# A change to a kernel

A Trainium2 kernel in raw Bass. Each change is traced through the code before it is run; then its result is given, and at the end why.

## The inputs

From the reference program:

~~~python
kernel_name = 'mk_gnn_preln_d4_gnn_r16_606a63'
~~~

The reference program's inputs, by name, type and shape:

~~~text
x: float32 [3125, 64]
src: int32 [100000]
dst: int32 [100000]
edge_type_8: int32 [100000]
edge_weight: float32 [100000]
edge_weight_n2: float32 [100000]
L0_gnn_W: float32 [64, 64]
L0_gnn_b: float32 [64]
L0_gnn_deg_coeff: float32 [2]
L0_gnn_coeff_param: float32 [3]
L0_gnn_scale_param: float32 [1]
L1_gnn_W_self: float32 [64, 64]
L1_gnn_b_self: float32 [64]
L1_gnn_W: float32 [8, 64, 64]
L1_gnn_att_src: float32 [8, 64]
L1_gnn_att_dst: float32 [8, 64]
L1_gnn_bias: float32 [8, 64]
L2_gnn_We1: float32 [128, 128]
L2_gnn_be1: float32 [128]
L2_gnn_We2: float32 [128, 1]
L2_gnn_be2: float32 [1]
L2_gnn_Wn1: float32 [192, 128]
L2_gnn_bn1: float32 [128]
L2_gnn_Wn2: float32 [128, 64]
L2_gnn_bn2: float32 [64]
L3_gnn_W_l: float32 [64, 256]
L3_gnn_b_l: float32 [256]
L3_gnn_W_r: float32 [64, 256]
L3_gnn_b_r: float32 [256]
L3_gnn_att: float32 [4, 64]
L3_gnn_bias_gat: float32 [64]
L3_gnn_gamma1: float32 [64]
L3_gnn_beta1: float32 [64]
L3_gnn_W1: float32 [64, 256]
L3_gnn_b1: float32 [256]
L3_gnn_W2: float32 [256, 64]
L3_gnn_b2: float32 [64]
L3_gnn_gamma2: float32 [64]
L3_gnn_beta2: float32 [64]
~~~

## The kernel

This version passes the check below. Parts that the changes do not touch are left out, as marked.

~~~python
from contextlib import ExitStack
import concourse.bass as bass
from concourse import mybir
ALU = mybir.AluOpType
ACT = mybir.ActivationFunctionType
AX = mybir.AxisListType
F32 = mybir.dt.float32
I32 = mybir.dt.int32
BF16 = mybir.dt.bfloat16
P = 128
N = 3125
NT = 25
NP = P * NT
NV = N // NT
E = 100000
K = 8
T = 784
EP = P * T
EL = E - (P - 1) * T
NG = T // K
LOOPS = NG // 2
D = 64
R = 8
H = 4
HD = H * D
HID = 128
FF = 256
NB = 5
NBATCH = NT // NB
# ... lines 30 to 34 left out
GW, NW = W // K, T // W
# ... lines 36 to 41 left out
FILL = [NT, NT + 1] + list(range(NT)) + list(range(NT + 2, NT + T // PB))
EARLY = 4
LATE = (22, 23)
ORDER = sorted(range(NT + T // PB), key=lambda t: (t + 1) / NT if t < NT else (t - NT + 1) / (T // PB))
UNITS = T // 4
W2 = HID + D
W3 = HD + H
# ... lines 49 to 56 stand in the diff
    def __init__(self, engine):
        self.engine, self.count = engine, {}
    def done(self, instruction, semaphore):
        self.count[semaphore.name] = self.count.get(semaphore.name, 0) + 1
        instruction.then_inc(semaphore, 1)
        self.engine.wait_ge(semaphore, self.count[semaphore.name])
class Beats:
    def __init__(self, engine, semaphore, each):
        self.engine, self.semaphore, self.each, self.g, self.k = engine, semaphore, each, 0, each
    def group(self, g):
        assert self.k == self.each, (self.semaphore.name, self.k)
        self.g, self.k = g, 0
    def add(self, instruction):
        instruction.then_inc(self.semaphore, 1)
        self.k += 1
    def wait(self, back=0):
        value = self.g * self.each + (self.k - back)
        if not isinstance(value, int) or value > 0:
            self.engine.wait_ge(self.semaphore, value)
    def done(self, instruction):
        self.add(instruction)
        self.wait()
# ... lines 79 to 84 left out
def quads(engine, body, apart=0):
    for g in range(6):
        body(g, g % 4, (g // 4, g // 2))
    with engine.Fori(0, (NG - 6 - apart) // 4) as i:
        for u in range(4):
            body(i * 4 + (6 + u), (6 + u) % 4, (i + (6 + u) // 4, i * 2 + (6 + u) // 2))
    for g in range(NG - apart, NG):
        body(g, g % 4, (g // 4, g // 2))
# ... lines 93 to 102 left out
def gnn_program(nc, x, src, dst, etype, adj_v, deg_v, w0, b0, deg_coeff, coeff_param, scale_param,
# ... lines 104 to 106 left out
    with ExitStack() as ctx:
        def sb(name, shape, dt=F32):
            return ctx.enter_context(nc.sbuf_tensor(name, shape, dt))
        def sem(name):
            return ctx.enter_context(nc.semaphore(name))
# ... lines 112 to 115 left out
        tab2, tab3 = dram("tab2", [NP, W2]), dram("tab3", [NP, W3])
        put1 = dram("put1", [EP + NP, 2 * R])
        put2, put3 = dram("put2", [EP + NP, HID]), dram("put3", [EP + NP, W3])
        rows1, rows2, rows3 = dram("rows1", [NP, 2 * R]), dram("rows2", [NP, HID]), dram("rows3", [NP, W3])
        spill1, spill3 = dram("spill1", [EP, D]), dram("spill3", [EP, HD])
# ... lines 121 to 123 left out
        meta = sb("meta", [P, NG, M_W], I32)
        ring = sb("ring", [P, GW, M_W], I32)
# ... lines 126 to 128 left out
        ns = sb("ns", [P, T])
# ... lines 130 to 133 left out
        score_sb = sb("score", [P, NP])
        hst_c = score_sb[:, 0:NB * D].rearrange("p (j c) -> p j c", c=D)
        hT_c = score_sb[:, NB * D:NB * D + BC].rearrange("p (j n) -> p j n", n=P)
        score = score_sb[:, 0:H * T].rearrange("p (h t) -> p h t", t=T)
# ... lines 138 to 145 left out
        xn, hn, agg = (sb(n, [P, NT, D]) for n in ("xn", "hn", "agg"))
# ... lines 147 to 174 left out
        arena = sb("arena", [P, AREA])
        psum = ctx.enter_context(nc.psum_tensor("psum", [P, 8, 512], F32))
        def area(at, *shape):
            n = 1
            for s in shape:
                n *= s
            assert at + n <= AREA
            v = arena[:, at:at + n]
            if len(shape) == 2:
                v = v.rearrange("p (a b) -> p a b", b=shape[1])
            if len(shape) == 3:
                v = v.rearrange("p (a b c) -> p a b c", b=shape[1], c=shape[2])
            return v
# ... lines 188 to 191 left out
        def bank(b, n=1):
            return psum[:, b:b + n, :].rearrange("p a b -> p (a b)")
        names = [("b0", D, b0), ("b_self", D, b_self), ("bias_rel", R * D, bias_rel), ("be1", HID, be1),
                 ("we2", HID, we2), ("bn2", D, bn2), ("b_l", HD, b_l), ("b_r", HD, b_r), ("att", HD, att),
# ... lines 196 to 213 left out
        words0 = arena[:, 26200:26200 + NG * 2 * K].bitcast(I32).rearrange("p (g w) -> p g w", w=2 * K)
        due_late = arena[0:1, 25200:25200 + GW * P].bitcast(I32).rearrange("o (u p) -> o u p", p=P)
        words0f = area(26200, NG, 2 * K)
# ... lines 217 to 232 left out
        hn_all = hn[:, :, :].rearrange("p i c -> p (i c)")
        piece_rows = hn_all[:, 0:PIECES * P].rearrange("p (w a c) -> p w a c", a=2, c=D)
        total0 = agg[:, :, :].rearrange("p i c -> p (i c)")
        g1, ds = quad(25200, D), area(12600, T, 2 * R)
        alpha1 = score[:, 0, :]
# ... lines 238 to 243 left out
        agg_all = agg[:, :, :].rearrange("p i c -> p (i c)")
# ... lines 245 to 254 left out
        red1 = area(4700, NB, D)
        tb2 = area(0, NB, W2)
        bn_rows = area(1000, NT, HID)
        g2, z2, hold2 = quad(0, W2), quad(6200, HID), area(10300, HID)
        pr2, e2, m2, st2 = area(10500, K, HID), area(11600, 4, K), pair(11700, D), pair(12800, 2 * D)
        agg2 = area(17100, NT, 2 * D)
        mst2, mT2, hidT2 = area(20300, NB, 2 * D), area(21000, BC), area(21700, BC)
# ... lines 262 to 268 stand in the diff
        hid3 = area(1700, 2, BC)
        red3 = area(3100, NB, D)
        bnv = area(3500, 6, D)
        x_in, blocks_in, edges_in, params_in = sem("x_in"), sem("blocks_in"), sem("edges_in"), sem("params_in")
        zero0_out, zero_out, zero3_out = sem("zero0_out"), sem("zero_out"), sem("zero3_out")
        cleared = [sem(f"cleared{s}") for s in range(4)]
        ends_in, fill_due_set = sem("ends_in"), sem("fill_due_set")
# ... lines 276 to 281 left out
        got = [sem(f"got{s}") for s in range(4)]
        kept = [sem(f"kept{s}") for s in range(4)]
# ... lines 284 to 290 left out
        rows_up = sem("rows_up")
        result_out = sem("result_out")
        padded, zeroed, consts = sem("padded"), sem("zeroed"), sem("consts")
        vec, turns = sem("vec"), sem("turns")
# ... lines 295 to 299 left out
        mixed_a, taken_a = sem("mixed_a"), sem("taken_a")
# ... lines 301 to 306 left out
        blocks_set, columns_up, spread0, alike_set, gained, taken0, apart = (
            sem(n) for n in ("blocks_set", "columns_up", "spread0", "alike_set", "gained", "taken0", "apart"))
        squared, norms_up, piece_up, piece_set, turned0, due_set = (
            sem(n) for n in ("squared", "norms_up", "piece_up", "piece_set", "turned0", "due_set"))
        similar, signs, bent, weighted, work0, summed0, sums_taken = (
            sem(n) for n in ("similar", "signs", "bent", "weighted", "work0", "summed0", "sums_taken"))
        made1, filled1, weights_set = sem("made1"), sem("filled1"), sem("weights_set")
# ... lines 314 to 320 stand in the diff
        soft_in, soft_exp = sem("soft_in"), sem("soft_exp")
        c_tail, c_turn, c_scan, c_back, c_in = (sem(n) for n in ("c_tail", "c_turn", "c_scan", "c_back", "c_in"))
        result_set = sem("result_set")
        ZEROS = 7 + 2 * NW
        def need(engine, semaphore, value):
            if not isinstance(value, int) or value > 0:
                engine.wait_ge(semaphore, value)
        def groups_at(s):
            return (NG - s + 3) // 4
        def after(n, s):
            return {1: 0, "2": 1, "3a": 2, 3: 3}[n] * groups_at(s) - (0 if n == 1 else 1)
        def last1(g):
            return isinstance(g, int) and g >= NG - 4
        def past(n, s):
            return {"1a": 0, "2": 1, "3a": 2}[n] * groups_at(s)
        def late(j, n):
            return not isinstance(j, int) or j >= n
        def before_of(g, s, uses, back=1):
            if isinstance(g, int):
                return (g - back) // 4, (g - back) // 2
            return uses[0] - (1 if s < back else 0), uses[1] - (back + 1 - s % 2) // 2
# ... lines 342 to 367 left out
        def group_rows(table, g, groups=1):
            return table[0:EP, :].rearrange(by_edge, t=T)[:, bass.ds(g * K, groups * K), :]
        def states_before(n, s):
            return groups_at(s) * (n if s % 2 == 0 else min(n, 2))
        def clear(engine, table, count, width, semaphore):
            engine.dma_start(table.rearrange("p (n w) -> p n w", w=width),
                             over(zero[:, 0:width].unsqueeze(1), P, count, width)).then_inc(semaphore, 16)
        def clear_columns(engine, table, at, columns, parts, semaphore):
            engine.dma_start(table[0:EP, :].rearrange(by_edge, t=T)[:, bass.ds(at, columns), :].rearrange("p t c -> p (t c)").rearrange("p (n w) -> p n w", n=parts),
                             over(zero[:, 0:columns * table.shape[1] // parts].unsqueeze(1), P, parts, columns * table.shape[1] // parts)).then_inc(semaphore, 16)
# ... lines 378 to 381 left out
        def last_block_load(engine, tile, array):
# ... lines 383 to 386 left out
            engine.dma_start(tile[rest:rest + 1, (PIECES - 1) * P:(PIECES - 1) * P + E % P], array[whole + rest * P:E].unsqueeze(0)).then_inc(blocks_in, 16)
        block = ctx.enter_context(nc.Block())
        @block.sync
        def _(sp):
# ... lines 391 to 395 left out
            with nc.allow_non_contiguous_dma(reason="the last edge of each early window"):
                sp.dma_start(ends_w[0:1, :], dst[W * P - 1:EARLY * W * P:W * P].unsqueeze(0)).then_inc(ends_in, 16)
            def edge_load(tile, array):
                for lo, hi in ((0, SPREAD), (SPREAD, P - 1)):
                    sp.dma_start(tile[lo:hi, 0:T], array[lo * T:hi * T].rearrange("(p t) -> p t", t=T)).then_inc(edges_in, 16)
                sp.dma_start(tile[P - 1:P, 0:EL], array[EP - T:E].unsqueeze(0)).then_inc(edges_in, 16)
            def edge_loads():
                sp.wait_ge(padded, 8)
                edge_load(ints[:, 1:T + 1], dst)
                with nc.allow_non_contiguous_dma(reason="one neighbour of each partition's edges"):
                    sp.dma_start(ints[1:P, 0:1], dst[T - 1::T].unsqueeze(1)).then_inc(edges_in, 16)
                    sp.dma_start(ints[0:P - 1, T + 1:T + 2], dst[T::T].unsqueeze(1)).then_inc(edges_in, 16)
# ... lines 408 to 422 left out
            def ring_load(n, g, s, *used):
                for semaphore, value in used:
                    need(sp, semaphore, value)
                sp.dma_start(ring[:, s, :], meta[:, bass.ds(g, 1), :].rearrange("p a w -> p (a w)")).then_inc(ring_in[s], 16)
            def clear_window(w):
                clear_columns(sp, put1, w * W, W, 1, zero_out)
                clear_columns(sp, put2, w * W, W, GW, zero_out)
# ... lines 430 to 462 left out
            def spill1a(g, s, use):
                sp.wait_ge(got[s], use * 16 * K + 16 * K)
                sp.dma_start(group_rows(spill1, g), g1[:, s, :, :]).then_inc(kept[s], 16)
            def load1a(g, s, uses):
                if late(g, 4):
                    ring_load("1a", g, s, (got[s], uses[0] * 16 * K))
                if late(g, 3) and not last1(g - 3):
                    spill1a(g - 3, (s - 3) % 4, before_of(g, s, uses, 3)[0])
            quads(sp, load1a, apart=4)
            def table2(b):
                sp.wait_ge(taken, 15 + b + 1)
                sp.wait_ge(rows_up, b + 1)
                sp.sem_inc(turns, 1)
                sp.dma_start(tab2.rearrange(by_node, i=NT)[:, bass.ds(b * NB, NB), :], tb2).then_inc(tab_out, 16)
                at = bass.ds(b * NB, NB)
                sp.dma_start(rows2.rearrange(by_node, i=NT)[:, at, :], bn_rows[:, at, :]).then_inc(rows_out, 16)
            for b in range(NBATCH):
# ... lines 480 to 496 stand in the diff
                sp.wait_ge(taken_a, 10 + 3 * b + 3)
                sp.wait_ge(rows_up, NBATCH + 2 * b + 2)
                sp.sem_inc(turns, 1)
                sp.dma_start(tab3.rearrange(by_node, i=NT)[:, bass.ds(b * NB, NB), :], tb3[:, bass.ds(b * NB, NB), :]).then_inc(tab_out, 16)
                at = bass.ds(b * NB, NB)
                sp.dma_start(rows3.rearrange(by_node, i=NT)[:, at, :], xr_rows[:, at, :]).then_inc(rows_out, 16)
            for b in range(NBATCH):
                table3(b)
# ... lines 505 to 511 stand in the diff
                    sp.wait_ge(made3b, g - 3)
                sp.dma_start(gc3[:, s, :, :], group_rows(spill3, g)).then_inc(loaded[s], 16)
            for s in range(4):
                sp.wait_ge(kept[s], 16 * (2 * groups_at(s) - 1))
            sp.wait_ge(scored, NG)
            quads(sp, load3c)
# ... lines 518 to 522 left out
        def _(pool):
# ... lines 524 to 526 left out
            tally.done(pool.affine_select(out=ident[:, :], in_=ident[:, :], compare_op=ALU.not_equal, fill=1.0, base=0,
                                          pattern=[[-1, P]], channel_multiplier=1), consts)
            tally.done(pool.affine_select(out=lower[:, :], in_=ones[:, :], compare_op=ALU.is_gt, fill=0.0, base=0,
                                          pattern=[[-1, P]], channel_multiplier=1), consts)
            tally.done(pool.affine_select(out=upper[:, :], in_=ones[:, :], compare_op=ALU.is_gt, fill=0.0, base=0,
                                          pattern=[[1, P]], channel_multiplier=-1), consts)
            tally.done(pool.affine_select(out=valid[:, :], in_=ones[:, :], compare_op=ALU.is_ge, fill=0.0, base=NV - 1,
# ... lines 534 to 547 left out
            def ready(*waits):
                for semaphore, value in waits:
                    need(pool, semaphore, value)
                pool.sem_inc(turns, 1)
            def put(n, table, rows, batch=None):
                for i in range(NT) if batch is None else range(batch * NB, batch * NB + NB):
                    pool.indirect_dma_start(out=table[:, :], out_offset=bass.IndirectOffsetOnAxis(ap=zidx[:, i:i + 1], axis=0),
                                            in_=rows[:, i, :], in_offset=None).then_inc(put_out, 16)
            def hold(n, table, rows, index=dst0[:, 0:1]):
                pool.indirect_dma_start(out=rows, out_offset=None, in_=table[:, :],
                                        in_offset=bass.IndirectOffsetOnAxis(ap=index, axis=0)).then_inc(hold_in, 16)
            def gather(n, table, rows, word, h):
                for k in range(K):
# ... lines 561 to 566 stand in the diff
                pool.indirect_dma_start(out=rows, out_offset=None, in_=table[:, :], in_offset=last).then_inc(open_moved, 16)
                ready((ended, use))
                pool.indirect_dma_start(out=table[:, :], out_offset=last, in_=rows, in_offset=None).then_inc(open_moved, 16)
                ready((open_moved, 32 * n))
            def collect_batches(table, index, rows, landed, batches=range(NBATCH)):
                for i in range(batches[0] * NB, batches[-1] * NB + NB):
                    pool.indirect_dma_start(out=rows[:, i, :], out_offset=None, in_=table[:, :],
                                            in_offset=bass.IndirectOffsetOnAxis(ap=index[:, i:i + 1], axis=0)).then_inc(landed[i // NB], 16)
            def collect(n, table, index, rows, before=None):
                for i in range(NT):
                    if before is not None and i and i % NB == 0:
                        ready((agg_in, 16 * (before + i)))
                    pool.indirect_dma_start(out=rows[:, i, :], out_offset=None, in_=table[:, :],
                                            in_offset=bass.IndirectOffsetOnAxis(ap=index[:, i:i + 1], axis=0)).then_inc(agg_in, 16)
            def add0(w):
                if w:
                    ready((apart, w * 2 + 2 * GW + 2))
                for u in range(GW):
                    if w == 0:
                        ready((apart, u * 2 + 3))
# ... lines 587 to 589 left out
                    for k in range(K):
                        pool.indirect_dma_start(out=weights0[:, :], out_offset=bass.IndirectOffsetOnAxis(ap=words0[:, g, k:k + 1], axis=0),
                                                in_=words0f[:, g, K + k:K + k + 1], in_offset=None).then_inc(added[u], 16)
# ... lines 593 to 610 left out
            def gather1(g, s, uses):
                ready((ring_in[s], uses[0] * 16 + 16), *(((kept[s], uses[0] * 16),) if late(g, 4) else ()))
                gather("1a", tab1, g1, M_REL, s)
            quads(pool, gather1)
# ... lines 615 to 618 left out
            collect_batches(state1, eidx, agg, arrived)
            for b in range(NBATCH):
                ready((rows_up, b + 1), (taken, 15 + b + 1))
                put(2, put2, bn_rows, b)
            ready((rows_out, 16 * (1 + NBATCH)), (tab_out, 16 * (1 + 2 * NBATCH)), (put_out, 16 * 2 * NT))
            hold(2, rows2, hold2)
            def gather2(g, s, uses):
                ready((ring_in[s], (uses[0] + past("2", s)) * 16 + 16),
                      *(((summed2, g - 3), (made2, g - 3)) if not isinstance(g, int) or g >= 4 else ()))
                gather("2", tab2, g2, M_SRC, s)
            quads(pool, gather2)
            whole_segments(2, state2, 2, open_sum[:, 0:2 * D])
            collect_batches(state2, eidx, agg2, arrived)
            for b in range(NBATCH):
                ready((taken_a, 10 + 3 * b + 3), (rows_up, NBATCH + 2 * b + 2), *(((zero3_out, 16 * NG),) if b == 0 else ()))
                put(3, put3, xr_rows, b)
            ready((rows_out, 16 * (1 + 2 * NBATCH)), (tab_out, 16 * (1 + 3 * NBATCH)), (put_out, 16 * 3 * NT))
# ... lines 636 to 643 stand in the diff
                ready((loaded[s], uses[0] * 16 + 16 * (1 + after(3, s))), *(((heads3, g - 1),) if late(g, 2) else ()))
                for k in range(KD, K):
                    message = pool.tensor_tensor(y3[:, s % 2, k, :].rearrange("p (h c) -> p h c", c=D),
                                                 gc3[:, s, k, 0:HD].rearrange("p (h c) -> p h c", c=D),
                                                 over(score[:, :, bass.ds(g * K, K)][:, :, k:k + 1], P, H, D), ALU.mult)
                message.then_inc(made3b, 1)
            quads(pool, messages3)
            whole_segments(3, state3, 4, open_sum[:, 0:D])
            collect(3, state3, eidx, agg)
        PARAMS = 16 * (7 + 5 + len(row_loads) + 5)
        @block.scalar
        def _(act):
# ... lines 656 to 670 left out
            for table in (state1, state2, state3):
                act.dma_start(table[EP:EP + P, :], zero[:, 0:table.shape[1]]).then_inc(zero_out, 16)
                act.dma_start(table[EP + P:, :], zero[0:1, 0:table.shape[1]]).then_inc(zero_out, 16)
# ... lines 674 to 687 left out
            with nc.allow_non_contiguous_dma(reason="bias columns"):
                act.dma_start(colb[:, 0:1], bn1.unsqueeze(1)).then_inc(params_in, 16)
                act.dma_start(colb[:, 1:3], b_f1.rearrange("(a p) -> p a", a=2)).then_inc(params_in, 16)
                for half in range(2):
                    act.dma_start(colb[half * D:(half + 1) * D, 3:4], b0.unsqueeze(1)).then_inc(params_in, 16)
# ... lines 693 to 695 left out
            def deviation_of(use, b):
                act.wait_ge(root_in, use + 1)
                at = bass.ds(b * NB, NB)
                act.activation(lnv[:, 2, at], lnv[:, 1, at], ACT.Sqrt, bias=sc[:, 13:14], scale=1.0 / D).then_inc(root_out, 1)
            def lift(s, b, read=None):
                act.wait_ge(turned, 5 * s + b + 1)
                if read is None or isinstance(b, int) and b == 0:
# ... lines 703 to 730 left out
            def pick1(u, h):
# ... lines 732 to 734 left out
                if late(u, 2):
# ... lines 736 to 747 left out
            def load1c(g, s, uses):
                act.wait_ge(kept[s], uses[0] * 16 + 16)
# ... lines 750 to 752 left out
            def messages1(g, s, use, again):
                rows = g1 if last1(g) else gc1
                if last1(g):
                    act.wait_ge(got[s], 16 * K * groups_at(s))
                else:
                    act.wait_ge(loaded[s], use * 16 + 16)
                if again:
                    act.wait_ge(filled1, (g - 3) * K + 1)
                    act.wait_ge(states_out[s], use * 16)
# ... lines 762 to 782 left out
            def keep_states(use, work, run, table, rows, g, s, uses):
# ... lines 784 to 787 left out
                act.dma_start(group_rows(table, g, 2), rows[:, s:s + 2, :, :].rearrange("p a k d -> p (a k) d")).then_inc(states_out[s], 16)
            def pass_sums(use, work, run, reset, table, rows):
                def marks_and_states(g, s, uses):
# ... lines 791 to 795 left out
                    act.activation(reset[:, s:s + 2, :, 1:K], over(marks.unsqueeze(2), P, 2, D, K - 1), ACT.Copy).then_inc(resets, 1)
                    if late(g, 2):
                        keep_states(use, work, run, table, rows, g - 2, (s - 2) % 4, before_of(g, s, uses, 2))
                act.wait_ge(weights_set, use + 1)
# ... lines 800 to 802 left out
            def ends2(b):
# ... lines 804 to 807 left out
                act.activation(tb2[:, 2:4, 0:HID], halves[:, :, 0:HID], ACT.Copy).then_inc(rows_up, 1)
# ... lines 809 to 842 left out
            def rows3_of(b):
                for n, j in enumerate(ACT3):
# ... lines 845 to 847 left out
                    act.activation(xr_rows[:, i, 0:HD], sides[:, HD:2 * HD], ACT.Copy).then_inc(rows_up, 1)
# ... lines 849 to 861 left out
            def keep3a(g, s, uses):
                act.wait_ge(got[s], (uses[0] + past("3a", s)) * 16 * K + 16 * K)
                act.dma_start(group_rows(spill3, g), g3[:, s, :, 0:HD]).then_inc(kept[s], 16)
            quads(act, keep3a)
            for s in range(4):
                act.wait_ge(kept[s], 16 * (2 * groups_at(s) - 1))
            for r in range(H):
                act.wait_ge(soft_in, 3 + r + 1)
                act.activation(score[:, r, :], score[:, r, :], ACT.Exp).then_inc(soft_exp, 1)
# ... lines 871 to 883 left out
        def _(pe):
            pe.wait_ge(consts, 8)
            def turn_blocks(first, last, use):
                for n, rows in ((0, keyt), (1, baset)):
                    pe.wait_ge(blocks_set, use * 2 + n + 1)
# ... lines 889 to 892 left out
            pe.wait_ge(apart, 1)
# ... lines 894 to 915 left out
            pe.wait_ge(apart, 2 * GW + 2)
# ... lines 917 to 941 left out
            def spread(column, b, at):
                return pe.matmul(bank(b)[:, at:at + P], lhsT=over(column, P, P), rhs=ident[:, :], start=True, stop=True)
            def carry(use, tail, width):
                pe.wait_ge(c_tail, use + 1)
                pe.transpose(bank(0)[0:width, 0:P], tail, ident[:, :]).then_inc(c_turn, 1)
                pe.wait_ge(c_scan, use + 1)
# ... lines 948 to 981 left out
            spread(flags[:, 0:1], 2, 0).then_inc(spread_up, 1)
            spread(flags[:, 1:2], 2, P).then_inc(spread_up, 1)
# ... lines 984 to 1044 left out
            def sift1(u, h):
                pe.wait_ge(hot1, u + 1)
                if late(u, 2):
# ... lines 1048 to 1053 left out
            def source_scores(u, h):
                spread1_of(u, h)
                if late(u, 1):
# ... lines 1057 to 1063 left out
            carry(4, y1[:, (NG - 1) % 4, K - 1, :], D)
            pe.wait_ge(c_in, 5)
            products(2, lambda b: mix(2, b, wrel_all, wself_full[:, :]))
            def mix2(b):
                need(pe, rows_up, b)
                mix(3, b, we1_full[:, :, :].rearrange("d a f -> d (a f)"), cut=False)
            products(3, mix2)
            pe.wait_ge(rows_up, NBATCH)
            pe.wait_ge(taken, 4 * NBATCH)
            def add_up(n, rows_of, banks, per_bank, width, g, s, uses, filled, steps, used, each, reads, summed):
                pe.wait_ge(got[s], (uses[0] + past(n, s)) * 16 * K + 16 * K)
                pe.wait_ge(filled, g * steps + K)
                if not isinstance(g, int) or g >= 2:
                    pe.wait_ge(used, (g - 2) * each + reads)
                for j in range(banks):
                    columns = slice(j * per_bank, (j + 1) * per_bank)
                    place = bank(s % 2 * banks + j).rearrange("p (k c) -> p k c", c=width)
                    pe.matmul(place, lhsT=ident[:, :], rhs=rows_of[0][:, s, columns, 0:width], start=True, stop=False)
                    mm = pe.matmul(place, lhsT=ident[:, :], rhs=rows_of[1][:, s, columns, 0:width], start=False, stop=True)
                mm.then_inc(summed, 1)
            quads(pe, lambda g, s, uses: add_up("2", (g2, z2), 2, 4, HID, g, s, uses, filled2, K, work2, 2, 1, summed2))
# ... lines 1085 to 1114 left out
            def mix3(b):
                pe.wait_ge(lifted, place(5, b) + 1)
                for j in range(NB):
                    if j == 4:
                        pe.wait_ge(taken, 20 + min(b + 2, NBATCH))
                        for i in range(NB):
                            pe.matmul(bank(3)[:, NB * D + i * 2 * H:NB * D + (i + 1) * 2 * H], lhsT=hT_c[:, i, :],
                                      rhs=wla_full[:, :, :].rearrange("d a h -> d (a h)"), start=True, stop=True)
                    if j in (0, 4):
                        pe.wait_ge(rows_up, NBATCH + 2 * b + (j == 4))
# ... lines 1125 to 1131 left out
                if b < NBATCH - 1:
                    turn2(b + 1)
                if b:
                    mix3(b - 1)
                if b < NBATCH - 1:
                    mlp2(b + 1)
                turn_from(place(5, b), hst_c)
# ... lines 1139 to 1145 stand in the diff
            carry(9, heads[:, 0:H], H)
            def head_sum(g, s, uses):
                h = s % 2
                pe.wait_ge(made3, g * KD + KD)
                pe.wait_ge(made3b, g + 1)
                if not isinstance(g, int) or g >= 2:
                    pe.wait_ge(work3c, (g - 1) * 2)
                for head in range(H):
                    mm = pe.matmul(bank(h).rearrange("p (c k) -> p k c", k=K), lhsT=ident[:, :],
                                   rhs=y3[:, h, :, head * D:(head + 1) * D], start=(head == 0), stop=(head == H - 1))
                mm.then_inc(heads3, 1)
            quads(pe, head_sum)
            carry(10, run3[:, (NG - 1) % 4, :, K - 1], D)
# ... lines 1159 to 1185 left out
        def _(dve):
            tally = Tally(dve)
            def step(instruction):
                tally.done(instruction, vec)
            def spread(ap, *shape):
                return ap.to_broadcast(list(shape))
            dve.memset(zero[:, :], 0.0).then_inc(zeroed, 1)
            for tile, value in ((dst_b[:, (PIECES - 1) * P:], N - 1), (src_b[:, (PIECES - 1) * P:], N)):
                dve.memset(tile, value).then_inc(padded, 1)
            for tile in (adj_b, deg_b):
                dve.memset(tile[:, (PIECES - 1) * P:], 0.0).then_inc(padded, 1)
            for tile, value in ((ints[:, 0:T + 1], N), (ints[:, T + 1:T + 2], -1), (srci, N), (typei, 0)):
                dve.memset(tile, value).then_inc(padded, 1)
# ... lines 1199 to 1214 left out
            def keys_of(first, last):
# ... lines 1216 to 1224 left out
                step(dve.tensor_tensor(far, dst_at, spread(dstf[:, at, 0:1], PB, n, P), ALU.is_equal))
                step(dve.tensor_tensor(dst_at, rows_at, spread(piece_row[0:PB, at].unsqueeze(2), PB, n, P), ALU.subtract))
# ... lines 1227 to 1233 left out
            def columns(tile, n, use, *ranges):
                dve.wait_ge(columns_up, use * 2 + n + 1)
# ... lines 1236 to 1267 left out
            def take_gains(u, h):
                dve.wait_ge(gained, u + 1)
                dve.tensor_reduce(gain[:, bass.ds(u * 4, 4)], bank(2 + h)[:, 0:12].rearrange("p (k a) -> p k a", a=3), AX.X, ALU.add).then_inc(taken0, 1)
            def merge(first, batch, groups, units_done):
                dve.wait_ge(alike_set, units_done)
                dve.scalar_tensor_tensor(out=later[:, batch], in0=later[:, batch], scalar=1.0, in1=trash[:, batch], op0=ALU.min, op1=ALU.mult).then_inc(apart, 1)
                dve.wait_ge(taken0, units_done)
                dve.wait_ge(apart, first + 1)
                dve.tensor_tensor(words0f[:, groups, K:2 * K], by_group(base[:, batch]), by_group(gain[:, batch]), ALU.add)
                dve.tensor_tensor(words0[:, groups, 0:K], by_group(key[:, batch]), by_group(later[:, batch]), ALU.subtract).then_inc(apart, 1)
# ... lines 1278 to 1352 left out
            def norm_batch(use, b, squares_of=None):
# ... lines 1354 to 1362 left out
                dve.wait_ge(root_out, use + 1)
# ... lines 1364 to 1377 left out
            def nodes0(b):
# ... lines 1379 to 1381 left out
                dve.tensor_tensor(wh[:, bass.ds(b * NB, NB), :], bank(0)[:, 0:NB * D].rearrange("p (j c) -> p j c", c=D),
                                  spread(row["b0"].unsqueeze(1), P, NB, D), ALU.add).then_inc(taken, 1)
# ... lines 1384 to 1391 left out
            deg, cum, end, first_edge, has, at = (nodev[:, k, :] for k in range(6))
# ... lines 1393 to 1399 left out
            def one_hot(i, h, first):
# ... lines 1401 to 1403 left out
                for hots, place, width in ((hot_p, pn, P), (hot_i, im, NT)):
                    dve.tensor_tensor(hots[:, h * K:h * K + K, :], spread(ladder[:, 0:width].unsqueeze(1), P, K, width),
                                      spread(place[:, bass.ds(g * K, K)].unsqueeze(2), P, K, width), ALU.is_equal).then_inc(hot, 1)
# ... lines 1407 to 1409 left out
            dve.wait_ge(tallied, 1 + NG)
# ... lines 1411 to 1429 left out
            def mark(marks, g, k):
                return marks[:, bass.ds(g * K, K)][:, k:k + 1]
            def fill(beats, rows, first, g, s, k):
                if k == 0:
                    beats.group(g)
                beats.wait()
                before = rows[:, s, k - 1, :] if k else first if isinstance(g, int) and g == 0 else rows[:, (s - 1) % 4, K - 1, :]
                beats.add(dve.scalar_tensor_tensor(out=rows[:, s, k, :], in0=before, scalar=mark(ns, g, k), in1=rows[:, s, k, :],
                                                   op0=ALU.mult, op1=ALU.add))
            dve.wait_ge(turned0, 2)
            ends, group, rounds = cT[0:1, 0:P], cin[0:1, :], open_sum[0:1, :]
# ... lines 1441 to 1587 left out
            def over_partitions(use, source, width, op):
# ... lines 1589 to 1595 left out
                dve.wait_ge(c_turn, use + 1)
# ... lines 1597 to 1602 left out
                dve.wait_ge(c_back, use + 1)
# ... lines 1604 to 1659 left out
            def sum_in(beats, run, values, g, s):
                beats.group(g)
                beats.wait()
                before = zero[:, 0:D] if isinstance(g, int) and g == 0 else run[:, (s - 1) % 4, :, K - 1]
                beats.add(dve.scalar_tensor_tensor(out=values[:, :, 0], in0=before, scalar=mark(ns, g, 0), in1=values[:, :, 0],
                                                   op0=ALU.mult, op1=ALU.add))
            def sum_up(use, beats, run, reset, values, g, s, uses):
# ... lines 1667 to 1669 left out
                beats.wait()
# ... lines 1671 to 1679 left out
            dve.wait_ge(filled1, NG * K)
# ... lines 1681 to 1717 left out
            def nodes2(b):
# ... lines 1719 to 1721 left out
                beats2t.wait()
# ... lines 1723 to 1728 left out
                beats2t.wait()
# ... lines 1730 to 1740 left out
            def relu2(g, h):
                beats2.group(g)
                beats2.wait()
                dve.wait_ge(summed2, g + 1)
                beats2.add(dve.scalar_tensor_tensor(out=pr2, in0=bank(2 * h, 2).rearrange("p (k c) -> p k c", c=HID), scalar=0.0,
                                                    in1=spread(row["we2"].unsqueeze(1), P, K, HID), op0=ALU.max, op1=ALU.mult))
            def reduce2(g, h):
                beats2.wait()
                need(dve, gate2, g - 1 if not isinstance(g, int) else max(g - 1, 0))
                beats2.add(dve.tensor_reduce(e2[:, h, :], pr2, AX.X, ALU.add))
            def sum2(g, s, uses, k):
                h = s % 2
                if k == 0:
                    scans2.group(g)
                    dve.wait_ge(made2, g + 1)
                    if late(g, 2):
                        before = (s - 2) % 4
                        dve.wait_ge(states_out[before], (before_of(g, s, uses, 2)[0] + (1 + states_before(1, before))) * 16)
                start = isinstance(g, int) and g == 0 and k == 0
                prior = st2[:, h, k - 1, :] if k else st2[:, 1 - h, K - 1, :]
                scans2.wait(1 if k else 0)
                scans2.add(dve.scalar_tensor_tensor(out=st2[:, h, k, 0:D], in0=zero[:, 0:D] if start else prior[:, 0:D],
                                                    scalar=mark(ns, g, k), in1=m2[:, h, k, :],
                                                    op0=ALU.mult, op1=ALU.add))
                scans2.wait(1)
                scans2.add(dve.scalar_tensor_tensor(out=st2[:, h, k, D:2 * D], in0=lowest[:, :] if start else prior[:, D:2 * D],
                                                    scalar=mark(neg, g, k), in1=m2[:, h, k, :],
                                                    op0=ALU.add, op1=ALU.max))
            def edges2(g, s, uses):
                dve.wait_ge(loaded[s], uses[0] * 16 + 16 * (1 + after("2", s)))
                for k in range(K):
                    fill(fills2, z2, hold2, g, s, k)
                    if late(g, 2) and k == 1:
                        relu2(g - 2, s % 2)
                    if late(g, 2) and k == 3:
                        reduce2(g - 2, s % 2)
                    if late(g, 3):
                        sum2(g - 3, (s - 3) % 4, before_of(g, s, uses, 3), k)
            quads(dve, edges2)
            for g in range(NG - 3, NG):
                if g > NG - 3:
# ... lines 1782 to 1785 left out
            dve.wait_ge(scan2, NG * 2 * K)
# ... lines 1787 to 1800 left out
            step(dve.tensor_tensor(xn[:, :, :], xn[:, :, :], hn[:, :, :], ALU.add))
            beats2n = Beats(dve, node_vec[4], 1)
            def stage2(b):
# ... lines 1804 to 1808 left out
                dve.tensor_scalar(hst[:, :, :], hn[:, bass.ds(b * NB, NB), :], 1.0, None, ALU.mult).then_inc(staged, 1)
            def nodes2b(b):
                beats2n.group(b)
                dve.wait_ge(mixed, 20 + b + 1)
                red = area(22400, NB, D)
                beats2n.done(dve.tensor_tensor(red, bank(3)[:, 0:NB * D].rearrange("p (j c) -> p j c", c=D),
                                               spread(row["bn2"].unsqueeze(1), P, NB, D), ALU.add))
                dve.tensor_tensor(xn[:, bass.ds(b * NB, NB), :], xn[:, bass.ds(b * NB, NB), :], red, ALU.add).then_inc(taken, 1)
                dve.wait_ge(taken, 20 + b + 1)
            def nodes3(b):
                at = bass.ds(b * NB, NB)
                for j in DVE3:
                    dve.wait_ge(mixed_a, 10 + NB * b + j + 1)
                    if j == 4:
                        linear = bank(3)[:, NB * D:NB * D + NB * 2 * H].rearrange("p (j a) -> p j a", a=2 * H)
                        dve.tensor_copy(tb3[:, at, HD:W3], linear[:, :, 0:H])
                        dve.tensor_copy(xr_rows[:, at, HD:W3], linear[:, :, H:2 * H])
                    sides, i = bank(j % 3), b * NB + j
                    dve.tensor_copy(tb3[:, i, 0:HD], sides[:, 0:HD])
                    dve.tensor_copy(xr_rows[:, i, 0:HD], sides[:, HD:2 * HD]).then_inc(taken_a, 1)
            step(dve.tensor_scalar(rowb[:, 0:HD], row["att"], 1.0 - SLOPE, None, ALU.mult))
            att_relu = rowb[:, 0:HD]
            stage2(0)
            stage2(1)
            for b in range(NBATCH):
                nodes2b(b)
                norm_batch(11 + b, b)
                if b:
                    dve.wait_ge(turned, place(5, b - 1) + 1)
                dve.tensor_scalar(hst_c[:, :, :], hn[:, bass.ds(b * NB, NB), :], 1.0, None, ALU.mult).then_inc(staged, 1)
                if b:
                    nodes3(b - 1)
                if b + 2 < NBATCH:
# ... lines 1842 to 1889 stand in the diff
            segment_totals(6, score, f3, H, "max", neg[:, :], lambda: neg_last[:, :], spare3, lambda: penalty(late3))
            for r in range(H):
                step(dve.tensor_tensor(score[:, r, :], score[:, r, :], f3[:, r, :], ALU.subtract))
                dve.sem_inc(soft_in, 1)
            segment_totals(8, score, f3, H, "sum", ns[:, :], lambda: nl[:, :], spare3, lambda: first_last[:, :], ready=lambda r: dve.wait_ge(soft_exp, 3 + r + 1))
            step(dve.tensor_scalar(f3, f3, 1e-16, None, ALU.max))
            step(dve.reciprocal(f3, f3))
            step(dve.tensor_tensor(score, score, f3, ALU.mult))
# ... lines 1898 to 1903 left out
            def edges3c(g, s, uses):
                behind = late(g, 2)
                makes3.group(g)
# ... lines 1907 to 1909 left out
                for k in range(KD):
                    makes3.add(dve.tensor_tensor(y3[:, s % 2, k, :].rearrange("p (h c) -> p h c", c=D),
                                                 gc3[:, s, k, 0:HD].rearrange("p (h c) -> p h c", c=D),
                                                 spread(score[:, :, bass.ds(g * K, K)][:, :, k:k + 1], P, H, D), ALU.mult))
                    if behind and k == 0:
                        sum_in(sums3, run3, sums_of(s), g - 2, (s - 2) % 4)
                    if behind and k == 2:
                        sum_up(1, sums3, run3, reset3, sums_of(s), g - 2, (s - 2) % 4, before_of(g, s, uses, 2))
            quads(dve, edges3c)
            for g in (NG - 2, NG - 1):
# ... lines 1920 to 1922 left out
            dve.wait_ge(work3c, NG * 2)
# ... lines 1924 to 1927 left out
            step(dve.tensor_tensor(hn[:, :, :], hn[:, :, :], spread(row["bias_gat"].unsqueeze(1), P, NT, D), ALU.add))
            step(dve.tensor_tensor(xn[:, :, :], xn[:, :, :], spread(row["beta2"].unsqueeze(1), P, NT, D), ALU.add))
            dve.wait_ge(agg_in, 16 * NT)
            step(dve.scalar_tensor_tensor(out=agg[:, :, :], in0=agg[:, :, :], scalar=1.0 / H, in1=hn[:, :, :], op0=ALU.mult, op1=ALU.add))
            def batch_norm(n, gamma, beta):
                col = [bnv[:, k, :] for k in range(6)]
                def over_nodes(rows, use):
                    step(dve.tensor_reduce(col[0], rows.rearrange("p i c -> p c i"), AX.X, ALU.add))
                    dve.sem_inc(to_spread, 1)
                    dve.wait_ge(spread_up, 3 + use + 1)
                over_nodes(agg[:, :, :], 2 * n)
                step(dve.tensor_scalar(col[1], bank(0)[:, 0:D], 1.0 / N, None, ALU.mult))
                step(dve.tensor_tensor(agg[:, :, :], agg[:, :, :], spread(col[1].unsqueeze(1), P, NT, D), ALU.subtract))
                step(dve.tensor_tensor(cg, agg[:, :, :], agg[:, :, :], ALU.mult))
# ... lines 1942 to 1947 left out
                step(dve.tensor_tensor(agg[:, :, :], agg[:, :, :], spread(col[4].unsqueeze(1), P, NT, D), ALU.mult))
                if beta:
                    step(dve.tensor_tensor(agg[:, :, :], agg[:, :, :], spread(row[beta].unsqueeze(1), P, NT, D), ALU.add))
            batch_norm(0, "gamma1", "beta1")
            beats3n = Beats(dve, node_vec[6], 1)
            def nodes3b(b):
                beats3n.group(b)
                dve.wait_ge(mixed, 25 + b + 1)
                beats3n.done(dve.tensor_tensor(red3, bank(4)[:, 0:NB * D].rearrange("p (j c) -> p j c", c=D),
                                               spread(row["b_f2"].unsqueeze(1), P, NB, D), ALU.add))
                dve.tensor_tensor(agg[:, bass.ds(b * NB, NB), :], agg[:, bass.ds(b * NB, NB), :], red3, ALU.add).then_inc(taken, 1)
            node_phase(6, agg, nodes3b)
            dve.wait_ge(taken, 6 * NBATCH)
            batch_norm(1, "gamma2", None)
            tally.done(dve.tensor_tensor(xn[:, :, :], xn[:, :, :], agg[:, :, :], ALU.add), result_set)
# ... lines 1963 to 1981 left out
~~~

## The check

Each version is built for the chip and then run in the instruction-level simulator with its race detector on. The run must end, and the outputs must be finite and agree with the reference within bounds. A version can fail by a data race, a semaphore race, a deadlock, NaN or inf, wrong values, a read of memory that it has not written, or a refusal by the build. The simulator fills memory that was never written with NaN and refuses most reads of bytes that still belong to an earlier tile.

## Change 1, to the kernel above

~~~diff
--- before.py
+++ after.py
@@ -49,8 +49,7 @@
 SLOPE = 0.2
 M_SRC, M_REL, M_W = 0, K, 2 * K
 SPREAD = 112
-STEPS3 = 7
-READS3 = 3
+STEPS3 = 6
 KD = 5
 AREA = 27780
 class Tally:
@@ -262,7 +261,7 @@
         tb3 = area(8000, NT, W3)
         xr_rows = area(1400, NT, W3)
         g3, z3, hold3 = quad(0, W3), quad(8400, W3), area(16800, W3)
-        pr3, rs3, zl3 = area(17100, K, HD), area(19200, K, H), area(19300, K, H)
+        pr3, rs3 = area(17100, K, HD), area(19200, K, H)
         f3, spare3, late3 = area(19400, H, T), area(22600, T), area(23400, T)
         gc3, y3, st3 = quad(0, HD), pair(8400, HD), quad(12600, D)
         run3, reset3 = area(14700, 4, D, K), area(16800, 4, D, K)
@@ -314,7 +313,7 @@
         split1, spread1, hot1, sifting, picked1 = (sem(n) for n in ("split1", "spread1", "hot1", "sifting", "picked1"))
         apart1 = sem("apart1")
         filled2, summed2, work2, gate2, made2, scan2 = (sem(n) for n in ("filled2", "summed2", "work2", "gate2", "made2", "scan2"))
-        filled3, summed3, work3, scored = (sem(n) for n in ("filled3", "summed3", "work3", "scored"))
+        filled3, work3, scored = (sem(n) for n in ("filled3", "work3", "scored"))
         made3, made3b, heads3, work3c = sem("made3"), sem("made3b"), sem("heads3"), sem("work3c")
         resets, state_rows = sem("resets"), sem("state_rows")
         ended = sem("ended")
@@ -480,17 +479,15 @@
                 table2(b)
             sp.wait_ge(put_out, 16 * 2 * NT)
             sp.wait_ge(rows_out, 16 * (1 + NBATCH))
-            def load_group(n, put_rows, rows, filled_to, summed, g, s, uses):
+            def load_group(n, put_rows, rows, g, s, uses, *free):
                 again = not isinstance(g, int) or g >= 4
                 ring_load(n, g, s, *(((got[s], (uses[0] + past(n, s)) * 16 * K),) if again else ()))
                 if again:
-                    sp.wait_ge(filled_to, (g - 3) * K + 1)
-                    sp.wait_ge(summed, g - 3)
-                    if n == "3a":
-                        sp.wait_ge(work3, (g - 4) * STEPS3 + READS3)
+                    for semaphore, value in free:
+                        sp.wait_ge(semaphore, value)
                 sp.dma_start(rows[:, s, :, :], group_rows(put_rows, g)).then_inc(loaded[s], 16)
             def load2(g, s, uses):
-                load_group("2", put2, z2, filled2, summed2, g, s, uses)
+                load_group("2", put2, z2, g, s, uses, (filled2, (g - 3) * K + 1), (summed2, g - 3))
                 clear_columns(sp, put3, g * K, K, 2, zero3_out)
             quads(sp, load2)
             def table3(b):
@@ -505,7 +502,7 @@
             sp.wait_ge(put_out, 16 * 3 * NT)
             sp.wait_ge(rows_out, 16 * (1 + 2 * NBATCH))
             sp.wait_ge(tab_out, 16 * (1 + 3 * NBATCH))
-            quads(sp, lambda g, s, uses: load_group("3a", put3, z3, filled3, summed3, g, s, uses))
+            quads(sp, lambda g, s, uses: load_group("3a", put3, z3, g, s, uses, (filled3, (g - 3) * K)))
             def load3c(g, s, uses):
                 if not isinstance(g, int) or g >= 4:
                     sp.wait_ge(made3, (g - 3) * KD)
@@ -561,6 +558,11 @@
                     pool.indirect_dma_start(out=rows[:, h, k, :], out_offset=None, in_=table[:, :],
                                             in_offset=bass.IndirectOffsetOnAxis(ap=ring[:, h, word + k:word + k + 1], axis=0)
                                             ).then_inc(got[h], 16)
+            def gather_add(n, table, rows, word, h):
+                for k in range(K):
+                    pool.indirect_dma_start(out=rows[:, h, k, :], out_offset=None, in_=table[:, :],
+                                            in_offset=bass.IndirectOffsetOnAxis(ap=ring[:, h, word + k:word + k + 1], axis=0),
+                                            compute_op=ALU.add).then_inc(got[h], 16)
             def whole_segments(n, table, use, rows):
                 last = bass.IndirectOffsetOnAxis(ap=open_end[:, :], axis=0)
                 ready(*((states_out[s], 16 * states_before(n, s)) for s in range(4)))
@@ -636,8 +638,8 @@
             hold(3, rows3, hold3)
             def gather3(g, s, uses):
                 ready((ring_in[s], (uses[0] + past("3a", s)) * 16 + 16),
-                      *(((summed3, g - 3), (work3, (g - 4) * STEPS3 + READS3), (kept[s], (uses[0] + groups_at(s) - 1) * 16)) if not isinstance(g, int) or g >= 4 else ()))
-                gather("3a", tab3, g3, M_SRC, s)
+                      (filled3, g * K + K + (0 if isinstance(g, int) and g == NG - 1 else 1)))
+                gather_add("3a", tab3, g3, M_SRC, s)
             quads(pool, gather3)
             pool.wait_ge(weights_set, 2)
             def messages3(g, s, uses):
@@ -1139,7 +1141,6 @@
             mix3(NBATCH - 1)
             pe.wait_ge(taken_a, 10 + 3 * NBATCH)
             pe.wait_ge(rows_up, 3 * NBATCH)
-            quads(pe, lambda g, s, uses: add_up("3a", (g3, z3), 4, 2, HD, g, s, uses, filled3, K, work3, STEPS3, READS3, summed3))
             carry(6, tails[:, 0:H], H)
             carry(7, heads[:, 0:H], H)
             carry(8, tails[:, 0:H], H)
@@ -1842,48 +1843,58 @@
                     stage2(b + 2)
             nodes3(NBATCH - 1)
             dve.wait_ge(taken_a, 10 + 3 * NBATCH)
+            step(dve.tensor_reduce(agg[:, :, :], xr_rows[:, :, 0:HD].rearrange("p i (h c) -> p i c h", c=D), AX.X, ALU.add))
+            step(dve.tensor_tensor(agg[:, :, :], agg[:, :, :], spread(has.unsqueeze(2), P, NT, D), ALU.mult))
+            step(dve.scalar_tensor_tensor(out=hn[:, :, :], in0=agg[:, :, :], scalar=-1.0 / H, in1=hn[:, :, :], op0=ALU.mult, op1=ALU.add))
+            att_up = bank(4)[:, 0:HD]
+            step(dve.tensor_copy(att_up, att_relu))
             dve.wait_ge(hold_in, 16 * (PIECES + 3))
             fills3, beats3 = Beats(dve, filled3, K), Beats(dve, work3, STEPS3)
             halves3 = [slice(0, K // 2), slice(K // 2, K)]
-            def relu3(g, h, part):
+            def fill3(g, s, uses, k):
+                if k == 0:
+                    fills3.group(g)
+                    if late(g, 4):
+                        dve.wait_ge(scored, g - 3)
+                        dve.wait_ge(kept[s], (uses[0] + groups_at(s) - 1) * 16)
+                fills3.wait()
+                before = g3[:, s, k - 1, :] if k else hold3 if isinstance(g, int) and g == 0 else g3[:, (s - 1) % 4, K - 1, :]
+                fills3.add(dve.scalar_tensor_tensor(out=g3[:, s, k, :], in0=before, scalar=mark(ns, g, k), in1=z3[:, s, k, :],
+                                                    op0=ALU.mult, op1=ALU.add))
+            def relu3(g, s, use, part):
                 if part == 0:
                     beats3.group(g)
-                    dve.wait_ge(summed3, g + 1)
+                    dve.wait_ge(got[s], (use + past("3a", s)) * 16 * K + 16 * K)
                     need(dve, scored, g)
                 columns = halves3[part]
-                beats3.add(dve.scalar_tensor_tensor(out=pr3[:, columns, :], in0=bank(4 * h + 2 * part, 2).rearrange("p (k c) -> p k c", c=HD),
-                                                    scalar=0.0, in1=spread(att_relu.unsqueeze(1), P, K // 2, HD), op0=ALU.max, op1=ALU.mult))
+                beats3.add(dve.scalar_tensor_tensor(out=pr3[:, columns, :], in0=g3[:, s, columns, 0:HD],
+                                                    scalar=0.0, in1=spread(att_up.unsqueeze(1), P, K // 2, HD), op0=ALU.max, op1=ALU.mult))
             def reduce3(part):
                 columns = slice(part * K // 4, (part + 1) * K // 4)
                 beats3.wait(part)
                 beats3.add(dve.tensor_reduce(rs3[:, columns, :], pr3[:, columns, :].rearrange("p k (h c) -> p k h c", c=D), AX.X, ALU.add))
-            def linear3(g, s):
-                beats3.add(dve.tensor_tensor(zl3, g3[:, s, :, HD:W3], z3[:, s, :, HD:W3], ALU.add))
-            def score3(g):
+            def score3(g, s):
                 dve.wait_ge(work3, g * STEPS3 + STEPS3)
-                dve.tensor_tensor(score[:, :, bass.ds(g * K, K)].rearrange("p h k -> p k h"), rs3, zl3, ALU.add).then_inc(scored, 1)
+                dve.tensor_tensor(score[:, :, bass.ds(g * K, K)].rearrange("p h k -> p k h"), rs3, g3[:, s, :, HD:W3], ALU.add).then_inc(scored, 1)
             def edges3(g, s, uses):
                 dve.wait_ge(loaded[s], uses[0] * 16 + 16 * (1 + after("3a", s)))
                 for k in range(K):
-                    fill(fills3, z3, hold3, g, s, k)
+                    fill3(g, s, uses, k)
                     if late(g, 3) and k == 0:
-                        score3(g - 3)
+                        score3(g - 3, (s - 3) % 4)
                     if late(g, 2):
                         if k in (1, 3):
-                            relu3(g - 2, s % 2, k // 2)
-                        if k == 2:
-                            linear3(g - 2, (s - 2) % 4)
+                            relu3(g - 2, (s - 2) % 4, before_of(g, s, uses, 2)[0], k // 2)
                         if k >= 4:
                             reduce3(k - 4)
             quads(dve, edges3)
-            score3(NG - 3)
+            score3(NG - 3, (NG - 3) % 4)
             for g in (NG - 2, NG - 1):
-                relu3(g, g % 2, 0)
-                linear3(g, g % 4)
-                relu3(g, g % 2, 1)
+                relu3(g, g % 4, g // 4, 0)
+                relu3(g, g % 4, g // 4, 1)
                 for part in range(4):
                     reduce3(part)
-                score3(g)
+                score3(g, g % 4)
             dve.wait_ge(scored, NG)
             for s in range(4):
                 dve.wait_ge(kept[s], 16 * (2 * groups_at(s) - 1))
~~~

### Trace

1. The diff, in order.
- Constants: `STEPS3` goes from 7 to 6 and `READS3` goes.
- Areas: `zl3` goes; `g3`, `z3`, `pr3` and `rs3` keep their places.
- Semaphores: `summed3` goes.
- SP: `load_group` takes its release waits as arguments. Pass 3a waits only on `filled3 >= (g-3)*K`.
- Pool: `gather_add` accumulates table rows into `g3`. `gather3` waits on `ring_in` and a `filled3` value.
- PE: the 3a `add_up` goes.
- DVE: three new steps work on `agg`, `hn` and `xr_rows`. `att_up` is placed in PSUM bank 4. `fill3` writes `g3`, `relu3` reads it, and `score3` reads `g3[..., HD:W3]`. `linear3` goes.

2. Counts of `work3`. Each group adds two `relu3` and four `reduce3`, which is 6 = `STEPS3`. `reduce3(part)` does `beats3.wait(part)`. Part 0 has k=2 and waits for both relus. Part 1 has k=3 and waits for 2, and the later parts do the same. The count holds.

3. SP release of `z3`. For g=4, slot 0, the wait is `filled3 >= 8`, so all eight fills of group 0 are complete, and in the new code only `fill3` reads `z3`. `scored` and `got` are not needed for `z3`. The ring slot is still guarded by `got[s]`. For g=97 the wait is 752, the end of group 93. This closes.

4. Reuse of `g3` by `fill3`. For g=4 the waits are `scored >= 1` and `kept[0] >= (1 + 25 - 1)*16`. NG=98, so `groups_at(0)` is 25. Phase 1 adds 24 keeps in slot 0 because its last four groups are skipped; the 25th is the spill of group 0 by `keep3a`. `score3(0)` is issued in `edges3(3)` at k=0, before `edges3(4)`, so there is no cycle. `relu3` of group 0 is complete before `score3(0)` through the `work3` wait. This closes.

5. The fill chain against the accumulate. Does a fill read a predecessor that the DMA has already changed? Fill k of group g reads `g3[:, s, k-1, :]`. The first fill of group g+1 reads `g3[:, (s-1)%4, K-1, :]`. The gather waits for `filled3 >= g*8+9` in general, which covers that cross-group read. Each gather has a distinct destination [P, W3], and accumulating DMA from Pool is the allowed software path in the Trainium skill's DMA page. The order is right for every group that has a successor.

6. The last group in that wait. The constant is `0 if isinstance(g, int) and g == NG - 1 else 1`. `quads(pool, gather3)` uses `apart=0`. The first loop gives ints 0..5. `Fori(0, 92//4)` runs 23 trips of four and covers 6..97. `range(NG, NG)` is empty. Group 97 is therefore reached at i=22, u=3 as the expression `i*4 + 9`, which is not an int. Its wait is 97*8+8+1 = 785. `fills3` adds K per group, 784 in all. No printed line increments `filled3` again. Pool stops there. DVE then waits in `relu3(97, ...)` for `got[1]`, which never reaches its value. ACT's `keep3a` waits likewise. The run cannot end if it gets this far.

7. New DVE steps before the 3a loop. `tensor_reduce(agg, xr_rows[:, :, 0:HD]...)` reads every node row i = 0..24. Who writes those rows? `nodes3` on DVE writes `xr_rows[:, i, 0:HD]` for j in `DVE3`, incrementing `taken_a`. `rows3_of` on ACT writes `act.activation(xr_rows[:, i, 0:HD], sides[:, HD:2*HD], ACT.Copy).then_inc(rows_up, 1)` for j in `ACT3`. SP waits per batch on `taken_a >= 10+3b+3` and on `rows_up >= NBATCH+2b+2`, so three rows per batch come from DVE and two from ACT. The last batch needs `rows_up` = 15.

8. Is the ACT part ordered with the reduce? Directly before it stand `nodes3(NBATCH - 1)` and `dve.wait_ge(taken_a, 10 + 3 * NBATCH)`. Value 25 counts the DVE side only. `step` waits on `vec`, DVE's own count. The wait on `hold_in`, which depends on `rows_out` and so on `rows_up`, comes after the new steps. A transitive path remains: DVE's j=4 copy waits for `mixed_a`, and PE before j=4 waits `rows_up >= NBATCH + 2*b + 1`, which is 14 at b=4. That covers the first ACT row of the last batch but not the second. PE's own `rows_up >= 3*NBATCH` comes after its last mix, and nothing printed passes it to DVE before the reduce. Lines 1125 to 1131 of the mix are left out, but the printed wait asks for one row only.

9. So the ACT write of the second `ACT3` row of batch 4, with `rows_up` as its only printed signal, has no order with DVE's read of the same SBUF bytes. ACT and DVE are independent engines; the Trainium skill's architecture page says they synchronize only through semaphores. The old code read `xr_rows` only from SP and Pool after `rows_up`, so this reader is new and came without its wait.

10. Other new accesses. `agg` and `hn` are updated in place on DVE with a wait after each step. Algebraically, the spill now holds left plus right rows. With weights summing to 1, the surplus is the head-summed right row, which is subtracted as `-1/H` times `has`. This agrees. `att_up` is a 4-byte PSUM write, and `relu3` has one PSUM input and one SBUF input, which is legal. Bank 4's earlier users in the left-out mix lines cannot be seen. PE no longer writes banks in 3a. Fills into `g3` overlap `xr_rows` at 1400, but `loaded[s]` follows SP's waits on `rows_out`, `put_out` and `tab_out`, and DVE's own reads precede them.

11. Weighing. Two faults stand. The unordered read of ACT's last row of `xr_rows` comes before pass 3a begins. The unreachable 785 comes at the last gather of that pass. The race detector judges by order, so the read should be reported even if ACT happens to finish in time. The forecast is a data race on `xr_rows` first, with the hang behind it should the race go unreported.

Verdict before the run: it fails with a data race (chance of passing: 2 in 100).

### Result

The version failed with a data race.

~~~text
RaceCondition: Single-core race (core 0)
READ(arena) without proper synchronization with prior op WRITE(arena) which is Activation instruction #2628, but this READ is only synchronized with Activation instructions through #2626.
Prior Instruction I-7210 : ACT Activation out=[dt.float32@arena_set+7380:[[27780, 128], [1, 256]]] in=[dt.float32@psum_set+256:[[4096, 128], [1, 256]], 0, 1, 0] func=ActivationFunctionType.Copy  update:S[rows_up]++1
Current Instruction I-16807 : DVE TensorReduce wait:S[taken_a]>=25 out=[dt.float32@agg_set:[[1600, 128], [1, 1600]]] in=[dt.float32@arena_set+1400:[[27780, 128], [260, 25], [1, 64], [64, 4]]] op=AluOpType.add axis=AxisListType.X  update:S[vec]++1
~~~

## Trying a fix

Steps 8 and 9 found it: ACT I-7210 writes arena offset 7380, which is `xr_rows` row (7380 - 1400) / 260 = 23, while DVE I-16807 waits only on `taken_a` >= 25. DVE needs `rows_up` >= 15. Step 6's unreachable 785 is mended too.

~~~diff
--- before.py
+++ after.py
@@ -641,5 +641,5 @@
                       (filled3, g * K + K + (0 if isinstance(g, int) and g == NG - 1 else 1)))
                 gather_add("3a", tab3, g3, M_SRC, s)
-            quads(pool, gather3)
+            quads(pool, gather3, apart=4)
             pool.wait_ge(weights_set, 2)
             def messages3(g, s, uses):
@@ -1844,4 +1844,5 @@
             nodes3(NBATCH - 1)
             dve.wait_ge(taken_a, 10 + 3 * NBATCH)
+            dve.wait_ge(rows_up, 3 * NBATCH)
             step(dve.tensor_reduce(agg[:, :, :], xr_rows[:, :, 0:HD].rearrange("p i (h c) -> p i c h", c=D), AX.X, ALU.add))
             step(dve.tensor_tensor(agg[:, :, :], agg[:, :, :], spread(has.unsqueeze(2), P, NT, D), ALU.mult))
~~~

`rows_up` reaches 5 + 2*5 = 15 without any later DVE work, so the new wait orders all ten ACT rows and cannot block. With `apart=4` the loop runs 22 trips over groups 6 to 93, and 94 to 97 come as ints, so group 97 waits for 784, which the fills reach. The remaining risk is bank 4's earlier use in left-out lines, or a numeric slip in the new algebra; a pass is likely. Chance of passing: 83 in 100.

The patched version passed the check.

The pass confirms that waiting for count 15 closes the reported race and that pass 3a ends with the patched `gather3` loop; the patched version was not run on a chip. Both hunks cure, and the new wait adds no order beyond ACT's last row. Pool's loop now leaves its last four groups written out, and nothing of the change is given up. Neither hunk was tested alone. The doubt over bank 4 rested on left-out lines.

## Why change 1 failed

The rule comes from the Trainium skill's architecture page: engines run in parallel and meet only through semaphores, so a reader must be ordered after each writer's last write to the bytes it reads, by its own wait or through waits of other engines. Before the change, SP and Pool were the readers, after their own `rows_up` waits. The second fault's rule is that a wait for more than a semaphore's final count never ends. On a chip DVE could read row 23 before ACT has written it, giving wrong sums in `agg` and then `hn`; not run.

The trace in hindsight. The forecast of a data race was right. Steps 8 and 9 decided it, and they hold. Step 8 could not see the left-out mix lines; the message settles that they add no order for that write.

Step 6's second fault recounts, but the failing version was never run that far. Step 10's doubt on bank 4 is settled for the simulator by the pass, which also bears out its reading of the subtraction by `has`.

To carry over. When a new instruction reads a buffer that more than one engine fills, check for each writer that the reader is ordered after that writer's last write to the bytes read, and recount any indirect path through a third engine down to the exact value it waits for. Where a wait has a special case under `isinstance(g, int)`, check that the loop really passes that group as an int.
